# A change to a kernel

A Trainium2 kernel in raw Bass. Each change is traced through the code before it is run; then its result is given, and at the end why.

## The inputs

From the reference program:

~~~python
kernel_name = 'mk_conv_attn_hybrid_d2_conv_nhwc384_0b9d5f'
~~~

The reference program's inputs, by name, type and shape:

~~~text
x: float32 [8, 32, 32, 384]
L0_conv_qkv_w: float32 [384, 1152]
L0_conv_qkv_b: float32 [1152]
L0_conv_proj_w: float32 [384, 384]
L0_conv_proj_b: float32 [384]
L0_conv_rel_pos_h: float32 [63, 64]
L0_conv_rel_pos_w: float32 [63, 64]
L1_attn_Wq: float32 [384, 384]
L1_attn_Wk: float32 [384, 384]
L1_attn_Wv: float32 [384, 384]
L1_attn_Wo: float32 [384, 384]
L1_attn_bo: float32 [384]
L1_ffn_c_fc_1: float32 [1536, 32]
L1_ffn_c_fc_2: float32 [1, 12]
L1_ffn_c_proj_1: float32 [32, 1536]
L1_ffn_c_proj_2: float32 [12, 1]
~~~

## The kernel

This version passes the check below. Parts that the changes do not touch are left out, as marked.

~~~python
from contextlib import ExitStack
import concourse.bass as bass
from concourse import mybir
F32 = mybir.dt.float32
F16 = mybir.dt.float16
BF16 = mybir.dt.bfloat16
ALU = mybir.AluOpType
ACT = mybir.ActivationFunctionType
AX = mybir.AxisListType
P = 128
IMG = 32
T = IMG * IMG
NT = T // P
C = 384
NC_ = C // P
NH = 6
HD = 64
NPAIR = NH // 2
BANK = 512
# ... lines 20 to 22 left out
NF = FF // P
FA, FB = 32, 12
# ... lines 25 to 29 left out
RING = 4
# ... lines 31 to 35 left out
def slot(h):
    return (h % 2) * NPAIR + h // 2
def own(h):
    return slice(0, HD) if h % 2 == 0 else slice(HD, P)
# ... lines 40 to 50 left out
def allocate(nc, ctx, m):
    def sb(name, shape, dt):
        return ctx.enter_context(nc.sbuf_tensor(name, shape, dt))
# ... lines 54 to 57 left out
    m.bqk = sb("bqk", [P, 2 * NPAIR], F32)
# ... lines 59 to 62 left out
    m.rel_hi = sb("rel_hi", [P, 2, NREL], F16)
    m.rel_lo = sb("rel_lo", [P, 2, NREL], F16)
# ... lines 65 to 85 left out
    m.kc = sb("kc", [P, NH, T], F16)
    m.v = sb("v", [P, NT, NH, VW], F16)
    m.p32 = sb("p32", [P, RING, 2, BANK], F32)
# ... lines 89 to 100 left out
    m.idle = sb("idle", [P, 1], F32)
    m.ps = ctx.enter_context(nc.psum_tensor("ps", [P, 8, BANK], F32))
class Prologue:
# ... lines 104 to 141 left out
        _, hi, _ = self.pieces[i]
# ... lines 143 to 145 left out
        _, hi, lo = self.pieces[i]
# ... lines 147 to 211 left out
        nc.vector.tensor_copy(m.rel_hi[:, :, :], self.relf).then_inc(s["rel_hi"], 1)
# ... lines 213 to 243 left out
        def carve(ap, op, fill_value, base, pattern, mult, made="filled"):
# ... lines 245 to 316 left out
    def ready(self, pe):
        pe.wait_ge(self.s["lo_done"], len(self.pieces))
        pe.wait_ge(self.s["const_dve"], 1)
class Counters:
    def __init__(self, nc, ctx, prefix, **each):
        self.handles = {n: ctx.enter_context(nc.semaphore(f"{prefix}_{n}")) for n in each}
        self.each, self.image = each, 0
    def of(self, image):
        view = Counters.__new__(Counters)
        view.handles, view.each, view.image = self.handles, self.each, image
        return view
    def __getitem__(self, name):
        return self.handles[name]
    def at(self, name, n):
        return self.image * self.each[name] + n
# ... lines 332 to 335 left out
class Norm:
    COUNTS = dict(transposed=6, copied=6, stats=6, agg=3, mean_mm=1, mean_out=1, dev=2, dev2=1, var_mm=1, var_eps=1, rstd=1, shift=1,
# ... lines 338 to 340 left out
        self.mean_g, self.dev, self.tvar, self.veps, self.rstd, self.shift = (m.small[:, i, 0:NC_] for i in range(6))
# ... lines 342 to 346 left out
    def transposes(self, pe, n, bank):
        c, hf = n // 2, n % 2
        for t in range(4 * hf, 4 * hf + 4):
            mm = self.nc.tensor.transpose(self.m.ps[:, bank, (t % 4) * P:(t % 4 + 1) * P], self.m.xin[:, t, c * P:(c + 1) * P], self.m.ident[:, :])
# ... lines 351 to 358 left out
    def average(self, pe, bank, value):
        for i in range(NC_):
            near = [k for k in range(NC_) if abs(k - i) <= 1]
            for k in near:
                mm = self.nc.tensor.matmul(self.m.ps[:, bank, i:i + 1], self.m.group[:, k, i * P:(i + 1) * P], value(k),
# ... lines 364 to 370 left out
    def deviations(self, dve):
        nc, s, m = self.nc, self.s, self.m
        nc.vector.tensor_tensor(self.dev, m.gmv[:, :, 0], self.mean_g, ALU.subtract).then_inc(s["dev"], 1)
# ... lines 374 to 382 left out
    def root(self, pool):
        self.nc.gpsimd.tensor_tensor(self.rstd, self.veps, self.m.minus_half[:, 0:NC_], ALU.pow).then_inc(self.s["rstd"], 1)
    def shifts(self, dve):
        dve.wait_ge(self.s["rstd"], self.s.at("rstd", 1))
        self.nc.vector.scalar_tensor_tensor(self.shift, self.mean_g, -1.0, self.rstd, ALU.mult, ALU.mult).then_inc(self.s["shift"], 1)
    def normalise(self, act, n):
# ... lines 389 to 391 left out
        if n >= 2:
            act.wait_ge(s["lo"], s.at("lo", n - 1))
        self.nc.scalar.activation(tiles(self.held(n)), self.unit(n), ACT.Identity, scale=self.rstd[:, c:c + 1],
                                  bias=self.shift[:, c:c + 1]).then_inc(s["normed"], 1)
    def high(self, act, n):
        c, hf = n // 2, n % 2
        act.wait_ge(self.s["normed"], self.s.at("normed", n + 1))
        self.nc.scalar.activation(self.m.xin_hi(c, 4 * hf, 4 * hf + 4), tiles(self.held(n)), ACT.Copy).then_inc(self.s["hi"], 1)
    def low(self, pool, n):
        c, hf = n // 2, n % 2
        half = slice(4 * hf, 4 * hf + 4)
        pool.wait_ge(self.s["hi"], self.s.at("hi", n + 1))
        self.nc.gpsimd.tensor_tensor(self.m.xin_lo(c, 4 * hf, 4 * hf + 4), tiles(self.held(n)), self.m.xin_hi(c, 4 * hf, 4 * hf + 4),
                                     ALU.subtract).then_inc(self.s["lo"], 1)
class FirstNorm(Norm):
    COUNTS = dict(Norm.COUNTS, lo=3, lo_dve=3)
# ... lines 408 to 416 left out
    def low(self, pool, n):
        self.subtract(pool, self.nc.gpsimd, n, "lo")
    def low_dve(self, dve, n):
        self.subtract(dve, self.nc.vector, n, "lo_dve")
    def subtract(self, eng, engine, n, name):
        c, hf = n // 2, n % 2
        half = slice(4 * hf, 4 * hf + 4)
        eng.wait_ge(self.s["hi"], self.s.at("hi", n + 1))
        engine.tensor_tensor(self.m.xin_lo(c, 4 * hf, 4 * hf + 4), tiles(self.held(n)), self.m.xin_hi(c, 4 * hf, 4 * hf + 4),
                             ALU.subtract).then_inc(self.s[name], 1)
    def ready(self, pe, c):
# ... lines 428 to 442 stand in the diff
        return self.m.xin_lo(k, t0, t1) if self.layer == 0 else self.m.lT[:, k, t0 * P:t1 * P]
    def out2(self, i):
        return flat(self.m.ps[:, self.bank[i]:self.bank[i] + 2, :])
    def pair_products(self, pe, i, input_ready=None, part=(0, 2 * 3 * NC_), channel_ready=None):
        nc, m, s = self.nc, self.m, self.s
        if self.before[i] and part[0] == 0:
            pe.wait_ge(s["lo"], s.at("lo", self.before[i]))
        steps = [(w, x, k) for k in range(NC_) for w, x in ((self.wh, self.high), (self.wh, self.low), (self.wl, self.high))]
        if input_ready is None:
            order = [(n, j) for n in range(len(steps)) for j in range(2)]
        else:
            order = [(n, j) for j in range(2) for n in range(len(steps))]
        for n, j in order[part[0]:part[1]]:
            w, x, k = steps[n]
            if input_ready is not None and n % 3 == 0:
                input_ready(pe, j, k)
            if channel_ready is not None and n % 3 == 0 and j == 0:
                channel_ready(pe, k)
            mm = nc.tensor.matmul(m.ps[:, self.bank[i] + j, :], w[:, k, self.order[i] * P:(self.order[i] + 1) * P], x(k, 4 * j, 4 * j + 4),
                                  start=(n == 0), stop=(n == len(steps) - 1))
        if part[1] == len(order):
            mm.then_inc(s["mm"], 1)
# ... lines 465 to 468 left out
    def pair_high(self, act, i, heads=(0, 1)):
        nc, m, s = self.nc, self.m, self.s
        act.wait_ge(s["mm"], s.at("mm", i + 1))
        f = self.order[i]
        for e in heads:
            h = 2 * (f % NPAIR) + e
            dst = m.qa if f < NPAIR else self.ka
            if self.layer == 0:
                nc.scalar.activation(dst[own(h), slot(h), :], self.out2(i)[own(h), :], ACT.Identity, bias=m.bqk[own(h), f:f + 1]).then_inc(s["hi"], 1)
            else:
                nc.scalar.activation(dst[own(h), slot(h), :], self.out2(i)[own(h), :], ACT.Copy).then_inc(s["hi"], 1)
    def pair_low(self, dve, i, heads=(0, 1)):
        nc, m, s, layer = self.nc, self.m, self.s, self.layer
        f = self.order[i]
        for e in heads:
# ... lines 484 to 488 left out
            else:
                dst = m.qa[other(h), slot(h), :] if is_q else m.kc[own(h), slot(h), :]
            dve.wait_ge(s["hi"], s.at("hi", 2 * i + e + 1))
            if layer == 0:
                last = nc.vector.scalar_tensor_tensor(dst, self.out2(i)[own(h), :], m.bqk[own(h), f:f + 1], src[own(h), slot(h), :],
                                                      ALU.add, ALU.subtract)
            else:
                last = nc.vector.tensor_tensor(dst, self.out2(i)[own(h), :], src[own(h), slot(h), :], ALU.subtract)
            if is_q and self.copied is None:
# ... lines 498 to 509 stand in the diff
        return (dst[rows, p, :].rearrange("p (w h) -> p w h", w=IMG),
                src[rows, parity * NPAIR + p, :].rearrange("p (h w) -> p w h", h=IMG))
    def turn(self, pool, part, p, parity):
        dst, src = self.turned(part, p, parity)
        self.nc.gpsimd.tensor_scalar(dst, src, 1.0, 0.0, ALU.mult, ALU.add).then_inc(self.s[("turned_hi", "turned_lo")[part]], 1)
# ... lines 515 to 533 stand in the diff
        for i in range(8):
            pos = 8 * n + i
            t0 = IMG - 1 - pos
            terms = ((m.rel_hi, m.qa, m.hT), (m.rel_hi, m.qb, m.lT), (m.rel_lo, m.qa, m.hT))
            for k, (r, q, turned) in enumerate(terms):
                for parity, axis in ((0, 0), (1, 0), (0, 1), (1, 1)):
                    rows = own(parity)
                    b = self.rel_base(parity, axis)
                    o = self.rel_out(n)[b:b + IMG, i, :].rearrange("p (s w) -> p s w", s=NPAIR)
                    x = q[rows, parity * NPAIR:(parity + 1) * NPAIR, :] if axis == 0 else turned[rows, :, :]
                    mm = nc.tensor.matmul(o, r[rows, axis, t0:t0 + IMG], x.rearrange("p s (a b) -> p s a b", a=IMG)[:, :, pos, :],
                                          start=(k == 0), stop=(k == 2), skip_group_check=True)
        mm.then_inc(s["rel_mm"], 1)
# ... lines 547 to 554 left out
    def rel_high(self, act, r):
        act.wait_ge(self.s["rel_mm"], self.s.at("rel_mm", r // 4 + 1))
        src, dst = self.rel_views(r, self.m.qa)
        self.nc.scalar.activation(dst, src, ACT.Copy).then_inc(self.s["rel_hi"], 1)
    def rel_low(self, dve, r):
        dve.wait_ge(self.s["rel_hi"], self.s.at("rel_hi", r + 1))
        src, hi = self.rel_views(r, self.m.qa)
        _, lo = self.rel_views(r, self.m.qb)
        self.nc.vector.tensor_tensor(lo, src, hi, ALU.subtract).then_inc(self.s["rel_lo"], 1)
    def v_products(self, pe, t, channels=range(NC_)):
        nc, m, s = self.nc, self.m, self.s
        if t == 0 and self.layer == 1:
            pe.wait_ge(s["lo"], s.at("lo", 8))
        if t >= 2:
            pe.wait_ge(s["v32"], s.at("v32", t - 1))
        steps = [(x, w, k) for k in range(NC_) for x, w in ((self.high, self.wh), (self.high, self.wl), (self.low, self.wh))]
        for n, (x, w, k) in enumerate(steps):
            if k not in channels:
                continue
            mm = nc.tensor.matmul(m.ps[:, 6 + t % 2, 0:C], flat_tile(x(k, t, t + 1)), w[:, k, 2 * C:3 * C],
                                  start=(n == 0), stop=(self.layer == 1 and n == len(steps) - 1))
        if channels[-1] < NC_ - 1:
            return
        if self.layer == 0:
            mm = nc.tensor.matmul(m.ps[:, 6 + t % 2, 0:C], m.ones16[:, :], m.bv16[:, :], start=False, stop=True)
        mm.then_inc(s["v_mm"], 1)
    def v_high(self, act, t):
        nc, m, s = self.nc, self.m, self.s
        act.wait_ge(s["v_mm"], s.at("v_mm", t + 1))
        nc.scalar.activation(m.v[:, t, :, 0:HD], m.ps[:, 6 + t % 2, 0:C].rearrange("p (h d) -> p h d", d=HD), ACT.Copy)
        nc.scalar.activation(m.o[:, t, :], m.ps[:, 6 + t % 2, 0:C], ACT.Copy).then_inc(s["v32"], 1)
    def v_low(self, pool, t):
        pool.wait_ge(self.s["v32"], self.s.at("v32", t + 1))
        self.nc.gpsimd.tensor_tensor(self.m.v[:, t, :, HD + 1:VW], self.m.o[:, t, :].rearrange("p (h d) -> p h d", d=HD), self.m.v[:, t, :, 0:HD],
                                     ALU.subtract).then_inc(self.s["v_lo"], 1)
def flat_tile(ap):
    return ap if len(ap.shape) == 2 else ap.rearrange("p t q -> p (t q)")
class Attention:
    COUNTS = (dict(scores=48, exp=48, hi=48, pl_dve=24, pl_pool=48, pv=48, use=116, free=116, combined=6, row=96, recip=12,
# ... lines 594 to 596 left out
    def __init__(self, nc, m, layer, s, proj, norm=None, next_in=None):
        self.nc, self.m, self.layer, self.s, self.proj, self.norm_, self.next_in = nc, m, layer, s, proj, norm, next_in
        self.ka = m.ka0 if layer == 0 else m.qb
        self.causal = layer == 1
# ... lines 601 to 612 left out
        self.prologue = [("max", 0, n) for n in range(self.NTL)]
# ... lines 614 to 631 left out
        if norm is not None:
            for n in range(2 * NC_):
                steps[NORM_STEPS[0] + 2 * n].append(("unit", n))
            steps[NORM_STEPS[1]].append(("mean",))
            steps[NORM_STEPS[1] + 2].append(("variance",))
# ... lines 637 to 651 stand in the diff
        return i % 2 == 0
    def wait_hi(self, eng, i):
        eng.wait_ge(self.s["hi"], self.s.at("hi", i + 1))
    def wait_lo(self, eng, i):
        eng.wait_ge(self.s["pl_pool"], self.s.at("pl_pool", i + 1))
# ... lines 657 to 661 left out
    def prologue_part(self, t):
        return self.prologue[self.beside_v[t]:self.beside_v[t + 1]]
    def early(self, i):
        return [u for u in self.uses_at[i][:2] if u[0] == "max" or u == ("row", 0)]
    def late(self, i):
        return self.uses_at[i][len(self.early(i)):]
    def bank(self, u):
        return self.banks[self.index[u]]
    def use(self, pe, u):
# ... lines 671 to 673 left out
        bank = self.bank(u)
        if u[0] == "max":
# ... lines 676 to 681 left out
            mm = nc.tensor.matmul(m.ps[:, bank, 0:w], m.qa[:, sl, qt * P:(qt + 1) * P], self.ka[:, sl, kh * BANK:kh * BANK + w],
                                  start=not diag, stop=True, skip_group_check=True)
        elif u[0] == "row":
            _, h = u
            pe.wait_ge(s["combined"], s.at("combined", h + 1))
            mm = nc.tensor.matmul(m.ps[0:NT, bank, 0:P], m.mxp[:, h % 2, 0, :], m.minus[:, :], start=True, stop=True, skip_group_check=True)
        elif u[0] == "unit":
            if u[1] == 0:
                pe.wait_ge(self.next_in, 16 * (self.norm_.s.image + 1))
            mm = self.norm_.transposes(pe, u[1], bank)
        elif u[0] == "mean":
            mm = self.norm_.means(pe, bank)
        elif u[0] == "variance":
            mm = self.norm_.variances(pe, bank)
        else:
            _, c, hf = u
            pe.wait_ge(s["out"], s.at("out", 4 * c + 3 + hf))
            for t in range(4 * hf, 4 * hf + 4):
                mm = nc.tensor.transpose(m.ps[:, bank, (t % 4) * P:(t % 4 + 1) * P], m.o[:, t, c * P:(c + 1) * P], m.ident[:, :])
        mm.then_inc(s["use"], 1)
    def score_tiles(self, pe, i):
        nc, m, s = self.nc, self.m, self.s
        h, g = i // self.NG, i % self.NG
# ... lines 705 to 710 stand in the diff
            pe.wait_ge(s["free"], s.at("free", self.scores_after[i] + 1))
        q = slice(q0, q0 + w)
        outs = [m.ps[:, 2 * (i % 2) + j, 0:w] for j in range(2)]
        keys = [slice((kt0 + j) * P, (kt0 + j + 1) * P) for j in range(2)]
        for j in range(2):
            nc.tensor.matmul(outs[j], self.ka[:, sl, keys[j]], m.qa[:, sl, q], start=True, stop=False)
            if self.layer == 0:
                nc.tensor.matmul(outs[j], self.ka[:, sl, keys[j]], m.qb[:, sl, q], start=False, stop=False)
            d0 = (kt0 + j) * P - q0
            if self.causal and 0 <= d0 < w:
                nc.tensor.matmul(outs[j][:, d0:d0 + P], m.identb[:, :], m.mask_kq[:, :], start=False, stop=False, skip_group_check=True)
        if i == 0 and self.proj.copied:
# ... lines 723 to 728 stand in the diff
    def weighted_values(self, pe, i):
        nc, m, s = self.nc, self.m, self.s
        h, g = i // self.NG, i % self.NG
        hf, kt0, q0 = self.groups[g]
        half = 2 * h + hf
        first = g == 0 or self.groups[g - 1][0] != hf
        if i == 0:
            pe.wait_ge(self.proj.s["v_lo"], self.proj.s.at("v_lo", NT))
# ... lines 737 to 740 left out
        work = []
# ... lines 742 to 752 left out
        for n, (c0, w, e, v) in enumerate(work):
            mm = nc.tensor.matmul(m.ps[:, 6 + half % 2, c0:c0 + w], e, v, start=(first and n == 0),
                                  stop=(g in self.last_of_half and n == len(work) - 1), skip_group_check=True)
        mm.then_inc(s["pv"], 1)
# ... lines 757 to 777 left out
    def high_part(self, act, i):
        m, w = self.m, self.cols(i)
        act.wait_ge(self.s["exp"], self.s.at("exp", i + 1))
        if i >= RING:
            act.wait_ge(self.s["pv"], self.s.at("pv", i - RING + 1))
        self.nc.scalar.activation(m.ph[:, i % RING, :, 0:w], m.p32[:, i % RING, :, 0:w], ACT.Copy).then_inc(self.s["hi"], 1)
    def ot_high(self, act, u):
# ... lines 785 to 795 stand in the diff
            self.high_part(act, i)
            for u in self.uses_at[i]:
                if u[0] == "ot":
                    self.ot_high(act, u)
                elif u[0] == "unit":
                    act.wait_ge(s["use"], s.at("use", self.index[u] + 1))
                    self.norm_.copy(act, u[1], self.bank(u))
            if i in self.norm_at:
                self.norm_.normalise(act, self.norm_at[i])
                self.norm_.high(act, self.norm_at[i])
        if self.norm_at:
            act.wait_ge(self.norm_.s["lo"], self.norm_.s.at("lo", 2 * NC_))
        for u in self.tail:
            self.ot_high(act, u)
    def release(self, dve, u):
        nc, m, s, r = self.nc, self.m, self.s, self.index[u]
        bank = self.bank(u)
        if u[0] == "max":
            _, h, n = u
            qt, kh, w = self.tiles[n]
            dve.wait_ge(s["use"], s.at("use", r + 1))
            nc.vector.reduce_max(m.mxp[:, h % 2, kh, qt:qt + 1], m.ps[:, bank, 0:w], AX.X).then_inc(s["free"], 1)
            if n == self.NTL - 1:
                self.combine(dve, h)
        elif u[0] == "row":
            _, h = u
            dve.wait_ge(s["use"], s.at("use", r + 1))
            if h >= 1:
                dve.wait_ge(s["row"], s.at("row", 16 * h))
            nc.vector.tensor_copy(m.rowt[:, :], m.ps[0:NT, bank, 0:P]).then_inc(s["free"], 1)
        elif u[0] == "unit":
            n = u[1]
            dve.wait_ge(self.norm_.s["copied"], self.norm_.s.at("copied", n + 1))
            self.norm_.stats(dve, n, bank).then_inc(s["free"], 1)
# ... lines 830 to 832 left out
        elif u[0] == "mean":
            dve.wait_ge(s["use"], s.at("use", r + 1))
            self.norm_.mean_out(dve, bank).then_inc(s["free"], 1)
            dve.wait_ge(s["free"], s.at("free", r + 1))
            self.norm_.deviations(dve)
        elif u[0] == "variance":
            dve.wait_ge(s["use"], s.at("use", r + 1))
            self.norm_.eps(dve, bank).then_inc(s["free"], 1)
            self.norm_.shifts(dve)
        else:
# ... lines 843 to 845 left out
            nc.vector.tensor_tensor(m.lT[:, c, half], m.ps[:, bank, :], m.hT[:, c, half], ALU.subtract).then_inc(s["free"], 1)
    def combine(self, dve, h):
        nc, m, s, both = self.nc, self.m, self.s, self.both
        dve.wait_ge(s["free"], s.at("free", self.index[("max", h, self.NTL - 1)] + 1))
        nc.vector.tensor_tensor(m.mxp[:, h % 2, 0, both], m.mxp[:, h % 2, 0, both], m.mxp[:, h % 2, 1, both], ALU.max).then_inc(s["combined"], 1)
    def low_part(self, eng, engine, i, sem, part):
# ... lines 852 to 869 left out
    def vector(self, dve, after_row=None):
        for i in range(self.N + LAG + 1):
            early, late = (self.early(i), self.late(i)) if i < self.N else ((), ())
            for u in early:
                self.release(dve, u)
                if u == ("row", 0) and after_row:
                    after_row()
            if i > LAG and (i - 1 - LAG) % self.NG in self.last_of_half:
                self.normalise(dve, i - 1 - LAG)
            if 1 <= i <= self.N and not self.even(i - 1):
                self.low_part(dve, self.nc.vector, i - 1, self.s["pl_dve"], 1)
            for u in late:
                self.release(dve, u)
            if i == self.N + LAG - 2:
                self.release(dve, self.tail[0])
        self.release(dve, self.tail[1])
    def gpsimd(self, pool, beside):
        nc = self.nc
        for i in range(self.N):
            if beside:
                beside(pool, i)
            self.low_part(pool, nc.gpsimd, i, self.s["pl_pool"], slice(0, 2) if self.even(i) else 0)
            if ("variance",) in self.uses_at[i]:
                pool.wait_ge(self.s["free"], self.s.at("free", self.index[("variance",)] + 1))
                self.norm_.root(pool)
            if i in self.norm_at:
                self.norm_.low(pool, self.norm_at[i])
# ... lines 897 to 902 left out
class OutProjection:
    BANKS = (0, 1, 2, 3, 6, 7, 0, 1)
    COUNTS = dict(biased=8, mm=8, added=8, stats=8, mv=8, eps=2, rstd=2, shift=2, normed=8)
    def __init__(self, nc, m, layer, s, attn, x_in=None):
        self.nc, self.m, self.layer, self.s, self.attn, self.x_in = nc, m, layer, s, attn, x_in
    def bias(self, pool, t):
# ... lines 909 to 916 left out
    def products(self, pe, t, channels):
# ... lines 918 to 929 left out
        for n, (x, w, k) in enumerate(steps):
            mm = nc.tensor.matmul(m.ps[:, self.BANKS[t], 0:C], x[:, k, t * P:(t + 1) * P], w[:, k, :],
# ... lines 932 to 961 left out
        self.nc.gpsimd.tensor_tensor(self.m.ln[:, 1, t], self.m.ln[:, 0, t], self.m.minus_half[:, t], ALU.pow).then_inc(self.s["rstd"], 1)
# ... lines 963 to 970 left out
    def vector(self, dve):
        for t in range(NT):
            self.add(dve, t)
            if t >= 1:
                self.aggregate(dve, t - 1)
            if t == 4:
                self.eps(dve, 0)
            self.statistics(dve, t)
            if t == 5:
                self.shift(dve, 0)
        self.aggregate(dve, NT - 1)
        self.eps(dve, 1)
        self.shift(dve, 1)
    def gpsimd(self, pool):
        for hf in range(2):
            self.root(pool, hf)
class LayerNorm:
    BANKS = ((4, 5, 2), (3, 6, 7))
    COUNTS = dict(transposed=6, hi=6, lo=6)
    def __init__(self, nc, m, s, proj):
        self.nc, self.m, self.s, self.proj = nc, m, s, proj
# ... lines 992 to 1003 left out
    def scalar(self, act):
        for t in range(4):
            self.proj.norm(act, t, self.m.o)
        for c in range(NC_):
            self.high(act, 0, c)
        for t in range(4, NT):
            self.proj.norm(act, t, self.m.o)
        for c in range(NC_):
            self.high(act, 1, c)
    def low(self, dve, hf, c):
        half = slice(hf * BANK, (hf + 1) * BANK)
        dve.wait_ge(self.s["hi"], self.s.at("hi", 3 * hf + c + 1))
        self.nc.vector.tensor_tensor(self.m.lT[:, c, half], self.m.ps[:, self.BANKS[hf][c], :], self.m.hT[:, c, half], ALU.subtract).then_inc(self.s["lo"], 1)
    def vector(self, dve):
        for hf in range(2):
            for c in range(NC_):
                self.low(dve, hf, c)
    def ready(self, pe, j, k):
        pe.wait_ge(self.s["lo"], self.s.at("lo", 3 * j + k + 1))
class FeedForward:
    NHID = RING
    PAIRS = NF // 2
    BANKS = (6, 0)
    COUNTS = dict(scaled=8, summed=8, offset=2, x2=8, x2_t=2, x2_hi=4, x2_lo=2, up=12, act=12, each=6, o2=2, spread=2, widened=4, added=8)
    def __init__(self, nc, m, s, proj):
        self.nc, self.m, self.s, self.proj = nc, m, s, proj
# ... lines 1030 to 1033 left out
    def scale(self, pool, t):
# ... lines 1035 to 1067 left out
    def x2_transposes(self, pe, hf):
        for t in range(4 * hf, 4 * hf + 4):
            pe.wait_ge(self.s["x2"], self.s.at("x2", t + 1))
            mm = self.nc.tensor.transpose(self.m.ps[0:FA, hf, (t % 4) * P:(t % 4 + 1) * P], self.x2[:, t, :], self.m.ident[:, :])
# ... lines 1072 to 1082 left out
    def up(self, pe, i):
# ... lines 1084 to 1090 left out
        for j in range(2):
            mm = self.nc.tensor.matmul(m.ps[:, j, :], m.c1[:, (f + j) * P:(f + j + 1) * P], self.stack[:, hf * BANK:(hf + 1) * BANK],
                                       start=True, stop=True)
        mm.then_inc(s["up"], 1)
    def table(self, act):
        self.nc.scalar.activation(self.m.idle[:, :], self.m.f2sum[:, :], ACT.Gelu)
# ... lines 1097 to 1101 left out
    def down(self, pe, n):
# ... lines 1103 to 1105 left out
        for q in range(4):
            mm = self.nc.tensor.matmul(m.ps[q * FA:(q + 1) * FA, 6 + hf, :], m.cp[:, f + q, :], m.p32[:, (2 * n + q // 2) % self.NHID, q % 2, :],
                                       start=(f == 0), stop=(f == NF - 4), skip_group_check=True)
        mm.then_inc(s["each"], 1)
    def o2_out(self, dve, hf):
        dve.wait_ge(self.s["each"], self.s.at("each", self.PAIRS // 2 * (hf + 1)))
        self.nc.vector.tensor_copy(self.o2[:, hf * BANK:(hf + 1) * BANK], self.m.ps[:, 6 + hf, :]).then_inc(self.s["o2"], 1)
    def spread(self, pe, hf):
        pe.wait_ge(self.s["o2"], self.s.at("o2", hf + 1))
        if hf == 1:
            pe.wait_ge(self.s["act"], self.s.at("act", 2 * self.PAIRS))
        for t in range(4 * hf, 4 * hf + 4):
            mm = self.nc.tensor.matmul(self.m.ps[:, self.BANKS[hf], t % 4 * FA:(t % 4 + 1) * FA], self.o2[:, t * P:(t + 1) * P], self.m.spread[:, :], start=True, stop=True)
        mm.then_inc(self.s["spread"], 1)
# ... lines 1120 to 1143 left out
def build(nc, x, qkv_w, qkv_b, proj_w, proj_b, rel_h, rel_w, wq, wk, wv, wo, bo, c_fc_1, c_fc_2, c_proj_1, c_proj_2, out):
# ... lines 1145 to 1151 left out
    with ExitStack() as ctx:
        m = Mem()
        allocate(nc, ctx, m)
        stored = ctx.enter_context(nc.semaphore("stored"))
        x_in = ctx.enter_context(nc.semaphore("x_in"))
        next_in = ctx.enter_context(nc.semaphore("next_in"))
        first_s = Counters(nc, ctx, "first", **FirstNorm.COUNTS)
        norm_s = Counters(nc, ctx, "gn", **Norm.COUNTS)
        qkv0_s, qkv1_s = (Counters(nc, ctx, f"qkv{n}", **Projections.COUNTS[n]) for n in range(2))
        attn0_s, attn1_s = (Counters(nc, ctx, f"attn{n}", **Attention.COUNTS[n]) for n in range(2))
# ... lines 1162 to 1167 stand in the diff
            w = Image()
            w.norm = Norm(nc, m, norm_s.of(b - 1)) if b else FirstNorm(nc, m, first_s)
# ... lines 1170 to 1178 stand in the diff
            w.attn0 = Attention(nc, m, 0, attn0_s.of(b), w.qkv0, w.next.norm if w.next else None, next_in)
            w.proj0 = OutProjection(nc, m, 0, proj0_s.of(b), w.attn0, x_in)
            w.ln = LayerNorm(nc, m, ln_s.of(b), w.proj0)
            w.qkv1 = Projections(nc, m, 1, qkv1_s.of(b))
            w.attn1 = Attention(nc, m, 1, attn1_s.of(b), w.qkv1)
# ... lines 1184 to 1214 stand in the diff
            attn0.tensor(pe, proj0.between(pe), beside_row)
            proj0.rest(pe)
            ln.tensor(pe, 0)
            qkv1.pair_products(pe, 0, ln.ready, (0, EACH // 2))
            ln.tensor(pe, 1)
            qkv1.pair_products(pe, 1, ln.ready, (0, EACH // 2))
# ... lines 1221 to 1224 left out
            for t in range(NT):
                qkv1.v_products(pe, t)
                if t == 3:
                    pe.wait_ge(qkv1.s["lo"], qkv1.s.at("lo", 2 * PAIRS))
# ... lines 1229 to 1232 left out
            if w.next:
                norm, after = w.next.norm, w.next.qkv0
                pe.wait_ge(norm.s["lo"], norm.s.at("lo", 2 * NC_))
                after.pair_products(pe, 0)
                pe.wait_ge(proj1.s["added"], proj1.s.at("added", 6))
                after.pair_products(pe, 1)
            pe.wait_ge(proj1.s["added"], proj1.s.at("added", NT))
            ff.x2_transposes(pe, 0)
            if w.next:
                after.pair_products(pe, 2, part=(0, SECOND))
            ff.x2_transposes(pe, 1)
            if w.next:
                after.pair_products(pe, 2, part=(SECOND, EACH))
            for i in range(2 * ff.PAIRS):
# ... lines 1247 to 1252 stand in the diff
                    ff.down(pe, i // 2 - 1)
                if i == 9:
                    ff.spread(pe, 0)
            if w.next:
                pe.wait_ge(ff.s["widened"], ff.s.at("widened", 2))
                after.v_products(pe, 0, range(NC_ - 1))
            ff.down(pe, ff.PAIRS - 1)
# ... lines 1260 to 1272 stand in the diff
                qkv1.pair_high(act, i)
            for t in range(NT):
                qkv1.v_high(act, t)
            attn1.scalar(act)
            ff.table(act)
            if w.next:
                w.next.qkv0.pair_high(act, 0)
            ff.x2_high(act, 0)
            if w.next:
                w.next.qkv0.pair_high(act, 1)
            ff.x2_high(act, 1)
            for i in range(2 * ff.PAIRS):
                ff.gelu(act, i)
# ... lines 1286 to 1299 stand in the diff
            ln.vector(dve)
            for i in range(PAIRS):
                qkv1.pair_low(dve, i)
            for u in attn1.prologue:
                attn1.release(dve, u)
            attn1.vector(dve)
            ff.input(dve)
            def low(i, heads=(0, 1)):
                if w.next:
                    w.next.qkv0.pair_low(dve, i, heads)
            ff.x2_low(dve, 0)
            ff.x2_low(dve, 1)
            low(0)
            for i in range(1, 4):
                low(i)
            ff.o2_out(dve, 0)
            low(4, (0,))
# ... lines 1317 to 1331 stand in the diff
            proj1.bias(pool, slice(0, NT))
            for t in range(NT):
                qkv1.v_low(pool, t)
            attn1.gpsimd(pool, None)
            for t in range(NT):
                ff.scale(pool, t)
                if t == 4:
# ... lines 1339 to 1344 stand in the diff
        def sync(sp, b, w):
            sp.wait_ge(stored, (b + 1) * STORES)
            sp.dma_start(m.x[:, :, :], d.x_tiles[b]).then_inc(x_in, 16)
            w.attn0.row_in(sp, 0)
            if w.next:
                sp.wait_ge(w.qkv0.s["v_mm"], w.qkv0.s.at("v_mm", NT))
# ... lines 1351 to 1359 left out
        with nc.Block() as block:
            @block.tensor
            def _(pe):
                prologue.tensor(pe)
                for b, w in enumerate(work):
                    tensor(pe, w, work[b - 1] if b else None)
# ... lines 1366 to 1383 stand in the diff
                for b, w in enumerate(work):
                    sync(sp, b, w)
                sp.wait_ge(stored, (images + 1) * STORES)
_INS = ['x', 'L0_conv_qkv_w', 'L0_conv_qkv_b', 'L0_conv_proj_w', 'L0_conv_proj_b', 'L0_conv_rel_pos_h', 'L0_conv_rel_pos_w',
# ... lines 1388 to 1403 left out
~~~

## The check

Each version is built for the chip and then run in the instruction-level simulator with its race detector on. The run must end, and the outputs must be finite and agree with the reference within bounds. A version can fail by a data race, a semaphore race, a deadlock, NaN or inf, wrong values, a read of memory that it has not written, or a refusal by the build. The simulator fills memory that was never written with NaN and refuses most reads of bytes that still belong to an earlier tile.

## Change 1, to the kernel above

~~~diff
--- before.py
+++ after.py
@@ -428,15 +428,16 @@
         for n in (2 * c, 2 * c + 1):
             self.low_wait(pe, n)
 class Projections:
-    COUNTS = (dict(mm=6, hi=12, lo=12, turned_hi=6, turned_lo=6, rel_mm=4, rel_hi=16, rel_lo=16, v_mm=8, v32=8, v_lo=8), dict(mm=6, hi=12, lo=12, v_mm=8, v32=8, v_lo=8))
+    COUNTS = (dict(mm=6, hi=12, lo=10, late_lo=2, turned_hi=6, turned_lo=6, rel_mm=4, rel_hi=16, rel_lo=16, v_mm=8, v32=8, v_lo=8), dict(mm=6, hi=12, lo=12, v_mm=8, v32=8, v_lo=8))
     def __init__(self, nc, m, layer, s):
         self.nc, self.m, self.layer, self.s = nc, m, layer, s
         self.wh, self.wl = m.wqkv_hi[layer], m.wqkv_lo[layer]
         self.ka = m.ka0 if layer == 0 else m.qb
         self.copied = None
         self.order = (0, 1, 2, 3, 4, 5) if layer == 0 else (0, 3, 1, 4, 2, 5)
-        self.bank = (4, 6, 2, 4, 2, 4) if layer == 0 else (0, 2, 4, 6, 0, 2)
-        self.before = (0, 0, 0, 2, 6, 8) if layer == 0 else (0, 0, 0, 0, 2, 4)
+        self.bank = (4, 6, 2, 4, 2, 2) if layer == 0 else (0, 2, 4, 6, 0, 2)
+        self.before = (0, 0, 0, 2, 6, 0) if layer == 0 else (0, 0, 0, 0, 2, 4)
+        self.late = None
     def high(self, k, t0, t1):
         return self.m.xin_hi(k, t0, t1) if self.layer == 0 else self.m.hT[:, k, t0 * P:t1 * P]
     def low(self, k, t0, t1):
@@ -498,12 +499,30 @@
                 last = nc.vector.tensor_copy(m.qc[own(h), slot(h), :], src[own(h), slot(h), :])
             elif layer == 1:
                 last = nc.vector.tensor_copy(self.ka[other(h), slot(h), :], src[own(h), slot(h), :])
-            last.then_inc(s["lo"], 1)
+            if layer == 0 and i == 2 * NPAIR - 1:
+                last.then_inc(s["late_lo"], 1)
+            else:
+                last.then_inc(s["lo"], 1)
     def copy_queries(self, sp, p):
         m, s = self.m, self.s
         sp.wait_ge(s["hi"], s.at("hi", 2 * p + 2))
         for h in (2 * p, 2 * p + 1):
             sp.dma_start(m.qc[own(h), slot(h), :], m.qa[own(h), slot(h), :]).then_inc(self.copied["queries"], 16)
+    def last_keys_out(self, act):
+        i = 2 * NPAIR - 1
+        f = self.order[i]
+        self.pair_high(act, i)
+        self.nc.scalar.activation(self.held_keys(), self.out2(i), ACT.Identity, bias=self.m.bqk[:, f:f + 1]).then_inc(self.late["whole"], 1)
+    def held_keys(self):
+        return self.m.p32[:, RING - 1, :, :].rearrange("p a b -> p (a b)")
+    def last_keys_low(self, pool, done):
+        m = self.m
+        pool.wait_ge(self.late["whole"], self.late.at("whole", 1))
+        pool.wait_ge(self.s["v_lo"], self.s.at("v_lo", done))
+        for h in (NH - 2, NH - 1):
+            self.nc.gpsimd.tensor_tensor(m.kc[own(h), slot(h), :], self.held_keys()[own(h), :], self.ka[own(h), slot(h), :],
+                                         ALU.subtract).then_inc(self.s["late_lo"], 1)
+        pool.wait_ge(self.s["late_lo"], self.s.at("late_lo", 2))
     def turned(self, part, p, parity):
         src, dst = ((self.m.qa, self.m.hT), (self.m.qb, self.m.lT))[part]
         rows = own(parity)
@@ -515,19 +534,20 @@
     def turn_all(self, pool):
         s = self.s
         for p in range(NPAIR):
-            pool.wait_ge(s["lo"], s.at("lo", 2 * p + 2))
-            for part in range(2):
+            for part, ready in enumerate(("hi", "lo")):
+                pool.wait_ge(s[ready], s.at(ready, 2 * p + 2))
                 for parity in range(2):
                     self.turn(pool, part, p, parity)
         pool.wait_ge(s["turned_lo"], s.at("turned_lo", NH))
     def rel_base(self, parity, axis):
         return (HD if parity == 0 else 0) + IMG * axis
+    REL_BANK = (4, 2, 0, 4)
     def rel_out(self, n):
-        return self.m.ps[:, 2 * (1 - n % 2):2 * (1 - n % 2) + 2, :].rearrange("p k (i c) -> p (k i) c", c=P)[:, :, 0:NPAIR * IMG]
+        return self.m.ps[:, self.REL_BANK[n]:self.REL_BANK[n] + 2, :].rearrange("p k (i c) -> p (k i) c", c=P)[:, :, 0:NPAIR * IMG]
     def rel_products(self, pe, n):
         nc, m, s = self.nc, self.m, self.s
-        if n >= 2:
-            pe.wait_ge(s["rel_lo"], s.at("rel_lo", 4 * (n - 1)))
+        if n == 3:
+            pe.wait_ge(s["rel_lo"], s.at("rel_lo", 4))
         if n == 0:
             pe.wait_ge(s["turned_hi"], s.at("turned_hi", NH))
             pe.wait_ge(s["turned_lo"], s.at("turned_lo", NH))
@@ -637,15 +657,16 @@
             self.norm_at = {NORM_STEPS[2] + 2 * n: n for n in range(2 * NC_)}
         for st in steps:
             st.sort(key=lambda u: (u != ("row", 0), u[0] != "max"))
-        self.beside_v = (0, 0, 0, 2, 8, 14, 20, 25, len(self.prologue)) if self.causal else (0, 0, 0, 0, 0, 0, 6, len(self.prologue))
+        self.beside_v = (0, 0, 0, 2, 8, 14, 20, 25, len(self.prologue))
         self.uses_at = steps
         self.tail = [("ot", NC_ - 1, hf) for hf in range(2)]
         self.index = {}
         for u in self.prologue + [u for st in steps for u in st] + self.tail:
             self.index[u] = len(self.index)
         assert norm is None and not self.causal or self.COUNTS[layer]["use"] == len(self.index) and self.COUNTS[layer]["scores"] == self.N
-        ahead = (4, 5, 0, 1, 2, 3) if self.causal else (4, 5, 2, 3)
-        self.banks = [ahead[r % len(ahead)] if r < len(self.prologue) else 4 + r % 2 for r in range(len(self.index))]
+        ahead = (4, 5, 0, 1, 2, 3) if self.causal else (0, 1)
+        first = len(self.prologue) + (not self.causal)
+        self.banks = [ahead[r % len(ahead)] if r < first else 4 + r % 2 for r in range(len(self.index))]
         self.last_use = [max((q for q in range(r) if self.banks[q] == self.banks[r]), default=None) for r in range(len(self.index))]
         self.scores_after = [max((q for q, bank in enumerate(self.banks) if bank in (2 * i, 2 * i + 1)), default=None) for i in range(2)]
     def even(self, i):
@@ -705,6 +726,8 @@
         hf, kt0, q0 = self.groups[g]
         w = self.cols(i)
         sl = slot(h)
+        if i == 1 and self.layer == 0 and self.proj.late:
+            pe.wait_ge(self.proj.late["whole"], self.proj.late.at("whole", 1))
         if i >= 2:
             pe.wait_ge(s["exp"], s.at("exp", i - 1))
         elif self.scores_after[i] is not None:
@@ -723,6 +746,8 @@
             pe.wait_ge(self.proj.copied["queries"], self.proj.copied.at("queries", 16 * NH))
         if g == 0:
             pe.wait_ge(s["row"], s.at("row", 16 * (h + 1)))
+        if g == 0 and self.layer == 0 and h == NH - 2:
+            pe.wait_ge(self.proj.s["late_lo"], self.proj.s.at("late_lo", 2))
         for j in range(2):
             mm = nc.tensor.matmul(outs[j], m.kc[crows(h), sl, keys[j]], m.qc[crows(h), sl, q], start=False, stop=True)
         mm.then_inc(s["scores"], 1)
@@ -785,11 +810,15 @@
         _, c, hf = u
         act.wait_ge(self.s["use"], self.s.at("use", self.index[u] + 1))
         self.nc.scalar.activation(self.m.hT[:, c, hf * BANK:(hf + 1) * BANK], self.m.ps[:, self.bank(u), :], ACT.Copy).then_inc(self.s["ot_hi"], 1)
+    def table(self, act):
+        self.nc.scalar.activation(self.m.idle[:, :], self.m.bqk[:, 0:1], ACT.Exp, scale=0.0)
     def scalar(self, act):
         nc, m, s = self.nc, self.m, self.s
         for i in range(self.N):
             w = self.cols(i)
             act.wait_ge(s["scores"], s.at("scores", i + 1))
+            if i == RING - 1 and self.layer == 0 and self.proj.late:
+                act.wait_ge(self.proj.s["late_lo"], self.proj.s.at("late_lo", 2))
             if i >= RING:
                 self.wait_lo(act, i - RING)
             nc.scalar.activation(m.p32[:, i % RING, :, 0:w], m.ps[:, 2 * (i % 2):2 * (i % 2) + 2, 0:w], ACT.Exp, scale=SCALE).then_inc(s["exp"], 1)
@@ -1162,6 +1191,7 @@
         proj0_s, proj1_s = (Counters(nc, ctx, f"proj{n}", **OutProjection.COUNTS) for n in range(2))
         ln_s = Counters(nc, ctx, "ln", **LayerNorm.COUNTS)
         ff_s = Counters(nc, ctx, "ff", **FeedForward.COUNTS)
+        late_s = Counters(nc, ctx, "late_keys", whole=1)
         copies_s = Counters(nc, ctx, "copies", queries=16 * NH)
         work = []
         for b in range(images):
@@ -1170,9 +1200,10 @@
             w.qkv0 = Projections(nc, m, 0, qkv0_s.of(b))
             if b:
                 w.qkv0.copied = copies_s.of(b - 1)
+                w.qkv0.late = late_s.of(b - 1)
             if b == 0:
                 w.qkv0.bank, w.qkv0.before = (6, 4, 2, 0, 4, 2), (0, 0, 0, 0, 4, 6)
-            w.with_v = ((0,), (1,), (2,), (3,), (), (), (), ()) if b else ((), (), (0,), (1,), (2,), (3,), (), ())
+            w.with_v = ((1,), (2,), (3,), (), (), (), (), ()) if b else ((), (), (0,), (1,), (2,), (3,), (), ())
             work.append(w)
         for b, w in enumerate(work):
             w.next = work[b + 1] if b + 1 < images else None
@@ -1184,31 +1215,44 @@
             w.proj1 = OutProjection(nc, m, 1, proj1_s.of(b), w.attn1)
             w.ff = FeedForward(nc, m, ff_s.of(b), w.proj1)
         prologue = Prologue(nc, ctx, m, d, work[0].norm, work[0].qkv0, stored)
-        REL_ORDER = list(range(16))
         RELS = 16
         PAIRS = 2 * NPAIR
         EACH = 6 * NC_
-        FILL = (0, 5, 5, 5, 5, 5, 5, 5, 5, 5, 5, 4)
-        HIGHS = (1, 2, 4, 5, 8, 9, 11, 11)
+        FILL = (0, 5, 5, 5, 5, 4, 4, 4, 4, 0, 0, 0)
+        HIGHS = (1, 2, 4, 5, 8, 9)
+        REL_STEP = 9
+        REL_HIGHS = (9, 10, 11, 11)
+        BESIDE_MAX = 9
         SPREADS = (7, 8, 9, 10)
         SECOND = 10
         def tensor(pe, w, before):
             qkv0, attn0, proj0, ln, qkv1, attn1, proj1, ff = w.qkv0, w.attn0, w.proj0, w.ln, w.qkv1, w.attn1, w.proj1, w.ff
-            for t in range(NT - 1):
+            for t in range(NT - 3):
                 if not before or t > 0:
                     qkv0.v_products(pe, t)
                 for n in w.with_v[t]:
                     if n == 0:
-                        pe.wait_ge(qkv0.s["lo"], qkv0.s.at("lo", 2 * PAIRS))
+                        pe.wait_ge(qkv0.s["lo"], qkv0.s.at("lo", 2 * PAIRS - 2))
+                        pe.wait_ge(qkv0.s["late_lo"], qkv0.s.at("late_lo", 2))
                     if before and n == 1:
+                        pe.wait_ge(qkv0.s["lo"], qkv0.s.at("lo", 2 * PAIRS - 2))
+                    if before and n == 2:
                         pe.wait_ge(before.ff.s["widened"], before.ff.s.at("widened", 4))
                     qkv0.rel_products(pe, n)
-                if t == 5 and not before:
-                    prologue.ready(pe)
-                if t == 5:
-                    pe.wait_ge(qkv0.s["rel_lo"], qkv0.s.at("rel_lo", RELS - 2))
-                for u in attn0.prologue_part(t):
-                    attn0.use(pe, u)
+            if not before:
+                prologue.ready(pe)
+                qkv0.v_products(pe, NT - 3)
+                qkv0.rel_products(pe, 3)
+            pe.wait_ge(qkv0.s["rel_hi"], qkv0.s.at("rel_hi", RELS))
+            pe.wait_ge(qkv0.s["rel_lo"], qkv0.s.at("rel_lo", RELS - 4))
+            for u in attn0.prologue:
+                attn0.use(pe, u)
+                n = u[2]
+                if before and n < BESIDE_MAX:
+                    qkv0.pair_products(pe, PAIRS - 1, part=(EACH * n // BESIDE_MAX, EACH * (n + 1) // BESIDE_MAX))
+                elif before and n < BESIDE_MAX + NC_:
+                    qkv0.v_products(pe, NT - 3, [n - BESIDE_MAX])
+            qkv0.v_products(pe, NT - 2)
             def beside_row():
                 qkv0.v_products(pe, NT - 1)
                 pe.wait_ge(qkv0.s["rel_lo"], qkv0.s.at("rel_lo", RELS))
@@ -1247,6 +1291,9 @@
                 ff.up(pe, i)
                 if FILL[i] and w.next:
                     after.fill(pe, 3 * EACH + sum(FILL[:i]), 3 * EACH + sum(FILL[:i + 1]))
+                if i == REL_STEP and w.next:
+                    pe.wait_ge(after.s["lo"], after.s.at("lo", 2 * PAIRS - 4))
+                    after.rel_products(pe, 0)
                 if i >= 3 and i % 2 == 1:
                     if i == 3 and w.next:
                         pe.wait_ge(after.s["lo"], after.s.at("lo", 4))
@@ -1260,13 +1307,17 @@
             if w.next:
                 after.v_products(pe, 0, range(NC_ - 1, NC_))
             ff.spread(pe, 1)
-        def scalar(act, w):
+        def scalar(act, w, before):
             qkv0, attn0, ln, qkv1, attn1, ff = w.qkv0, w.attn0, w.ln, w.qkv1, w.attn1, w.ff
             for t in range(NT):
                 qkv0.v_high(act, t)
                 for n in w.with_v[t]:
                     for r in range(4 * n, 4 * n + 4):
                         qkv0.rel_high(act, r)
+                if t == 4:
+                    attn0.table(act)
+                    if before:
+                        qkv0.last_keys_out(act)
             attn0.scalar(act)
             ln.scalar(act)
             for i in range(PAIRS):
@@ -1286,14 +1337,17 @@
                 for n in range(len(HIGHS)):
                     if HIGHS[n] == i and w.next:
                         w.next.qkv0.pair_high(act, 2 + n // 2, (n % 2,))
-        def vector(dve, w):
+                for r in range(4):
+                    if REL_HIGHS[r] == i and w.next:
+                        w.next.qkv0.rel_high(act, r)
+        def vector(dve, w, before):
             qkv0, attn0, proj0, ln, qkv1, attn1, ff = w.qkv0, w.attn0, w.proj0, w.ln, w.qkv1, w.attn1, w.ff
-            for r in REL_ORDER[:-2]:
+            for r in range(4 if before else 0, RELS - 2):
                 qkv0.rel_low(dve, r)
             for u in attn0.prologue:
                 attn0.release(dve, u)
             def after_row():
-                for r in REL_ORDER[-2:]:
+                for r in range(RELS - 2, RELS):
                     qkv0.rel_low(dve, r)
             attn0.vector(dve, after_row)
             proj0.vector(dve)
@@ -1317,15 +1371,21 @@
             ff.widen(dve, 0)
             ff.widen(dve, 1)
             low(4, (1,))
-            low(5, (0,))
+            for r in (0, 1):
+                if w.next:
+                    w.next.qkv0.rel_low(dve, r)
             ff.o2_out(dve, 1)
-            low(5, (1,))
+            for r in (2, 3):
+                if w.next:
+                    w.next.qkv0.rel_low(dve, r)
             ff.widen(dve, 2)
             ff.widen(dve, 3)
-        def gpsimd(pool, w):
+        def gpsimd(pool, w, before):
             qkv0, attn0, proj0, qkv1, attn1, proj1, ff = w.qkv0, w.attn0, w.proj0, w.qkv1, w.attn1, w.proj1, w.ff
             for t in range(NT):
                 qkv0.v_low(pool, t)
+                if t == 5 and before:
+                    qkv0.last_keys_low(pool, t + 1)
             attn0.gpsimd(pool, proj0.bias_tiles)
             proj0.gpsimd(pool)
             pool.wait_ge(proj0.s["normed"], proj0.s.at("normed", NT))
@@ -1339,6 +1399,7 @@
                     proj1.root(pool, 0)
             proj1.root(pool, 1)
             if w.next:
+                pool.wait_ge(proj1.s["rstd"], proj1.s.at("rstd", 2))
                 w.next.qkv0.turn_all(pool)
             for n in range(4):
                 ff.add(pool, n)
@@ -1366,18 +1427,18 @@
             @block.scalar
             def _(act):
                 prologue.scalar(act)
-                for w in work:
-                    scalar(act, w)
+                for b, w in enumerate(work):
+                    scalar(act, w, work[b - 1] if b else None)
             @block.vector
             def _(dve):
                 prologue.vector(dve)
-                for w in work:
-                    vector(dve, w)
+                for b, w in enumerate(work):
+                    vector(dve, w, work[b - 1] if b else None)
             @block.gpsimd
             def _(pool):
                 prologue.gpsimd(pool)
-                for w in work:
-                    gpsimd(pool, w)
+                for b, w in enumerate(work):
+                    gpsimd(pool, w, work[b - 1] if b else None)
             @block.sync
             def _(sp):
                 prologue.sync(sp)
~~~

### Trace

1. The diff, in order.
- `COUNTS[0]`: `lo` becomes 10, `late_lo=2` is new. `bank[5]` 4→2, `before[5]` 8→0, `late=None`.
- `pair_low`: pair 5 of layer 0 increments `late_lo`.
- New `last_keys_out`, `held_keys`, `last_keys_low`: `p32[:,3]`, `ka0`, `kc`, `whole`, `late_lo`.
- `turn_all`: part 0 waits on `hi`, part 1 on `lo`.
- `REL_BANK=(4,2,0,4)`; the only `rel_lo` wait left is at n=3.
- `Attention`: maxima use banks 0 and 1, with `first` = prologue+1. `score_tiles` gains waits on `whole` and `late_lo`, `scalar` gains one at i=3; a `table` method is added.
- `build`: `late_s`, `with_v`, `FILL`, `HIGHS`, `REL_STEP`. The rel n=0 work moves into the feed-forward of the previous image, and pair 5 into the maxima.
- A Pool wait on `rstd`; signatures take `before`.

2. Fill arithmetic. `EACH`=18; `FILL` sums to 20+16=36, which is pairs 3 and 4. Pair 3 ends at i=4 (20 steps ≥ 18), pair 4 at i=8. `HIGHS=(1,2,4,5,8,9)` gives pair 3 at 4,5 and pair 4 at 8,9, so each `mm` wait is fed by an `up`/`fill` that PE issues no later than that index. `hi` reaches 10 here and `last_keys_out` adds 2: total 12, as in `COUNTS`. `lo`: pairs 0 to 4 give 10; pair 5 gives `late_lo` 2.

3. Bank reuse in the feed-forward: is a bank overwritten before it is read? Pair 3 (banks 4,5) waits `lo` 2, which is pair 0. Pair 4 (2,3) waits `lo` 6, which covers pair 2. Rel n=0 (4,5) at i=9 waits `lo` 2*6-4=8, pair 3. The feed-forward holds 0,1 (`up`, x2) and 6,7 (`down`). Rel n=1 (2,3) waits `lo` 10, pair 4. Rel n=2 (0,1) waits `widened` 4, past the reader of `spread(pe,1)`. Rel n=3 (4,5) waits `rel_lo` 4, the low parts of n=0. All are covered.

4. A removed side effect: the old `lo` 12 wait fell after `o2_out(dve,1)`, which reads bank 7, and `v_products(1)` writes bank 7. Is that order lost? `lo` 10 precedes `o2_out(1)` on DVE. But PE ran `spread(pe,1)`, with `pe.wait_ge(self.s["o2"], self.s.at("o2", hf + 1))`, earlier. That line orders bank 7.

5. Deadlock near i=9. PE waits `lo` 8, `turned_hi` 6, `turned_lo` 6. DVE does `low(0..3)` before `o2_out(0)`, needing only `hi` 8, given by ACT at gelu 5. Pool reaches `turn_all` after `rstd` 2 and before `ff.add`, needing `hi`/`lo` up to 6. ACT's `rel_high(0)` after gelu 9 needs `rel_mm` 1, and `up(9)` precedes it on PE. DVE's `rel_low(1)` needs ACT at gelu 10, which needs `up(10)`, issued after. `low(4)` and `widen` 0,1 come before; PE's `widened` 2 wait falls after i=11. No cycle.

6. `turn_all` part 0 writes `hT` after `hi` 2p+2 only. Could layer 1's `hT` reads be open? `hi` follows `mm`, a PE increment issued after the layer 1 output projection. The Trainium skill says matmuls complete in program order, so those reads are over. It reads `qa[own]`, the bytes `hi` announces.

7. Next image, b≥1. PE: t=0 rel 1; t=1 v1, rel 2; t=2 v2, rel 3; then v3, v4. ACT takes v0, rel 4–7, v1, 8–11, v2, 12–15, v3, v4. `v_products(t)` waits `v32` t-1, always already queued on ACT. DVE starts at r=4, as r=0..3 ran before. Then PE waits `rel_hi` 16 and `rel_lo` 12 (r=0..11); DVE does 4..13 first. Banks 0,1 (n=2) and 2,3 (n=1) are free.

8. Maxima: n=0 runs pair 5 part (0,2), n=4 (8,10), n=8 (16,18), so `mm` 6 arrives. n=9,10,11 run `v_products(5,[0..2])` with `v32` ≥ 4, met by v_high(3) ahead of `last_keys_out` on ACT. Then v6 waits `v32` 5, v_high(4), also ahead. ACT waits `mm` 6; Pool at t=5 waits `v32` 6, `whole`, `v_lo` 6, all upstream. No cycle.

9. `p32[:,3]`: the previous reader is `ff.down(5)` (slots 2 and 3), earlier on PE than `mm` 6. The next writer is Exp at i=3, which waits `late_lo` 2. Operands: `out2(5)` and the flattened slot are both [P,1024]. The Pool reads SBUF only, at equal partitions `own(h)`, slots 2 and 5. Values are (psum+bias) minus the fp16 high part, as the DVE form gave.

10. Readers of the late keys. Scores at i=1 write banks 2,3: they wait `whole`, posted after both `pair_high` reads on ACT's strict FIFO. Head 4's `ka0` reads come after that. `kc` for head 4 is first read at g=0, behind `late_lo` 2. Image 0 has `late` None, but its PE waits `late_lo` 2 before rel 0. DVE raises it to 2, Pool to 4 in the next image; no wait mixes them.

11. Banks: r=0..15 alternate 0,1; r=16, `("row",0)`, is in bank 0. `scores_after[0]`=16, so scores 0 wait `free` 17. The row use must already precede score 0 on PE, since that tile waits `row` 16. r=17 takes bank 5, where rel n=3's r=14,15 may be unread. `beside_row` holds `rel_lo` RELS; where PE calls it relative to r=17 is in left-out lines. DVE's matching loop puts `after_row()` directly after the row. This stays open but leans safe.

12. Image 0: rel 0,1,2 at t=2,3,4, then v5 and rel 3. ACT's `with_v[5]=(3,)` matches. `table` reads `bqk` with scale 0 and writes a dead tile. The `xin` reload waits `v_mm` 8, after pair 5 on PE. Any prologue wait on a `lo` of 12 would be in left-out lines; none is printed.

13. Weighing: no printed line yields a fault. The riskiest new access is the Pool's read of `held_keys()` in `p32` slot 3, closed by the `late_lo` wait at `i == RING - 1`; second is rel n=3 in banks 4,5 against r=17, covered by `beside_row` if called straight after the row. The forecast is a pass.

Verdict before the run: it passes the check (chance of passing: 77 in 100).

### Result

The version passed the check. It also gave the right result on a Trainium2 chip.

## Why change 1 passed

A near version failed with a data race:

~~~text
RaceCondition: Serialization hazard (Pool instruction with Q7 core 4 reading SBUF partitions 64-79 then Pool instruction with Q7 core 0 reading SBUF partitions 64-79): the earlier instruction is Pool instruction #177 and engine Pool is only synchronized with Pool instructions through #174 when the current instruction issues; two Q7 cores both reading, or both writing, the same 16 SBUF partitions at the same time can corrupt data and hang the Pool engine (seen on trn2 hardware). Make the Pool engine wait for the earlier instruction's completion before it issues the current one.
Earlier instruction:
[cut]
~~~

From that version to this one (the hunks that bear on the fault; 6 others are left out):

~~~diff
--- before.py
+++ after.py
@@ -513,10 +516,12 @@
     def held_keys(self):
         return self.m.p32[:, RING - 1, :, :].rearrange("p a b -> p (a b)")
-    def last_keys_low(self, pool):
+    def last_keys_low(self, pool, done):
         m = self.m
         pool.wait_ge(self.late["whole"], self.late.at("whole", 1))
+        pool.wait_ge(self.s["v_lo"], self.s.at("v_lo", done))
         for h in (NH - 2, NH - 1):
             self.nc.gpsimd.tensor_tensor(m.kc[own(h), slot(h), :], self.held_keys()[own(h), :], self.ka[own(h), slot(h), :],
-                                         ALU.subtract).then_inc(self.late["low"], 1)
+                                         ALU.subtract).then_inc(self.s["late_lo"], 1)
+        pool.wait_ge(self.s["late_lo"], self.s.at("late_lo", 2))
     def turned(self, part, p, parity):
         src, dst = ((self.m.qa, self.m.hT), (self.m.qb, self.m.lT))[part]
@@ -1378,5 +1386,5 @@
                 qkv0.v_low(pool, t)
                 if t == 5 and before:
-                    qkv0.last_keys_low(pool)
+                    qkv0.last_keys_low(pool, t + 1)
             attn0.gpsimd(pool, proj0.bias_tiles)
             proj0.gpsimd(pool)
@@ -1392,4 +1400,5 @@
             proj1.root(pool, 1)
             if w.next:
+                pool.wait_ge(proj1.s["rstd"], proj1.s.at("rstd", 2))
                 w.next.qkv0.turn_all(pool)
             for n in range(4):
~~~

The tightest place is Pool order, not the `p32` slot. The message states the rule: two Q7 cores must not read, or write, the same 16 partitions without a completion wait between. A Pool instruction starting at partition 0 gives 64-79 to core 4; one starting at 64 gives them to core 0. That is the message's pair.

The change adds one such succession and loosens the wait on another. `last_keys_low` has an operand on `own(NH - 1)`, starting at 64, after 128-partition `v_low` work. In `turn_all`, part 0 now waits on `hi`, from ACT, so a parity 1 `turn` can follow `proj1.root(pool, 1)` early. The near version had neither `pool.wait_ge(self.s["v_lo"], self.s.at("v_lo", done))` nor `pool.wait_ge(proj1.s["rstd"], proj1.s.at("rstd", 2))`. This version adds both, and the `late_lo` wait protects `v_low` at t=6.

The message does not name the instructions. The `root`/`turn` site is likely, as it comes first in Pool's program. Before the change, `turn_all` waited on `lo` first; that comes from DVE, likely behind the layer 1 `shift`, which likely waits on `rstd` (body left out).

The halves themselves do not clash: each uses cores 0 to 3, on 0-63 or 64-127.

The trace in hindsight. The forecast was right. Steps 3, 8 and 9 carried it: bank reuse, part bounds (0,2), (8,10), (16,18), and the `p32` slot 3 readers and writer recount correctly. The decisive Pool ordering was never tested: step 9 looked only at the Pool's operands, and step 6 tested the `hi` wait only for `hT` readers and the `qa` bytes. Neither asked which Pool instruction came before, so the `v_lo` wait was read only for deadlock in step 8 and the `rstd` wait only in step 5. Steps 11 and 12 rested on left-out lines for `beside_row` and the prologue; the pass settles both doubts for the simulated run.

To carry over. When a change adds a Pool instruction starting at partition 64, or moves its wait to another engine's semaphore, check that Pool waits for completion of the neighbouring Pool instructions that start at 0 and cover the same partitions, before and after it.
